# Shorter layer-norm refinement chain, reordered routing-slot steps and a deeper unroll of the expert tile loops

A Trainium2 kernel in raw Bass, reviewed for correctness before it was run.

## The reference

~~~python
import numpy as np
import jax
import jax.numpy as jnp
def _softmax(x, axis=-1):
    return jax.nn.softmax(x, axis=axis)
def _gelu(x):
    return jax.nn.gelu(x, approximate=True)
def _silu(x):
    return jax.nn.silu(x)
def _sigmoid(x):
    return jax.nn.sigmoid(x)
def _layernorm(x, axis=-1, eps=1e-05):
    m = jnp.mean(x, axis=axis, keepdims=True)
    v = jnp.var(x, axis=axis, keepdims=True)
    return (x - m) / jnp.sqrt(v + eps)
def _scatter_add(tgt, idx, src, axis=0):
    return tgt.at[idx].add(src)
def _segment_sum(src, seg, n):
    return jax.ops.segment_sum(src, seg, n)
kernel_name = 'mk_decoder_postln_d1_seqx_r4_22f595'
def setup_inputs(seed: int=0):
    np.random.seed(seed)
    _w = jnp.asarray
    def _rec_inputs():
        import jax
        import jax.numpy as jnp
        _rk = jax.random.key(seed)
        x = -0.0003929 + 0.9999 * jax.random.normal(jax.random.fold_in(_rk, 1), (8, 256, 256), jnp.float32)
        _lenS = 256 - jax.random.randint(jax.random.fold_in(_rk, 7), (8,), 0, max(1, 256 // 4) + 1, jnp.int32)
        _lenS2 = 77 - jax.random.randint(jax.random.fold_in(_rk, 8), (8,), 0, max(1, 77 // 4) + 1, jnp.int32)
        _ctx_768P = jax.random.normal(jax.random.fold_in(_rk, 11), (8, 16, 192), jnp.float32)
        _ctx_768c = jax.random.dirichlet(jax.random.fold_in(_rk, 511), 0.3 * jnp.ones((16,), jnp.float32), (8, 77))
        _ctx_768t = jnp.einsum('bsk,bkd->bsd', _ctx_768c, _ctx_768P)
        _ctx_768t = _ctx_768t * jax.lax.rsqrt(jnp.mean(jnp.square(_ctx_768t)) + 1e-12) * 0.953939
        ctx_768 = -7.36909e-05 + 0.999899 * (_ctx_768t + 0.3 * jax.random.normal(jax.random.fold_in(_rk, 611), (8, 77, 192), jnp.float32))
        return (x, ctx_768)
    x, ctx_768 = _rec_inputs()
    def _L0_attn_setup():
        import jax, jax.numpy as jnp
        import numpy as np
        import math
        D_MODEL = 256
        N_HEADS = 16
        D_HEAD = D_MODEL // N_HEADS
        WINDOW = 64
        SCALE = 1.0 / math.sqrt(D_HEAD)
        def _window_mask(seq_len: int) -> jnp.ndarray:
            i = jnp.arange(seq_len)[:, None]
            j = jnp.arange(seq_len)[None, :]
            allowed = (j <= i) & (j > i - WINDOW)
            return jnp.where(allowed, 0.0, -jnp.inf).astype(jnp.float32)
        key = jax.random.key(seed)
        kx, kqkv, kout = jax.random.split(key, 3)
        x = jax.random.normal(kx, (2, 512, D_MODEL), dtype=jnp.float32)
        lim_qkv = math.sqrt(6.0 / (D_MODEL + 3 * D_MODEL))
        W_qkv = jax.random.uniform(kqkv, (D_MODEL, 3 * D_MODEL), dtype=jnp.float32, minval=-lim_qkv, maxval=lim_qkv)
        lim_out = math.sqrt(6.0 / (D_MODEL + D_MODEL))
        W_out = jax.random.uniform(kout, (D_MODEL, D_MODEL), dtype=jnp.float32, minval=-lim_out, maxval=lim_out)
        return {'x': x, 'W_qkv': W_qkv, 'W_out': W_out}
    _L0_attn_all = _L0_attn_setup()
    _L0_attn_in = {k: v for k, v in _L0_attn_all.items() if k in ('W_qkv', 'W_out')}
    del _L0_attn_all
    def _L0_xattn_setup():
        import jax, jax.numpy as jnp
        import numpy as np
        IMG_DIM, TXT_DIM, HID = (256, 192, 256)
        B, LQ, LK = (8, 512, 512)
        key = jax.random.key(seed)
        ks = jax.random.split(key, 8)
        s_img = 1.0 / np.sqrt(IMG_DIM)
        s_txt = 1.0 / np.sqrt(TXT_DIM)
        return {'image_features': jax.random.normal(ks[0], (B, LQ, IMG_DIM), jnp.float32), 'text_features': jax.random.normal(ks[1], (B, LK, TXT_DIM), jnp.float32), 'Wq': jax.random.uniform(ks[2], (IMG_DIM, HID), jnp.float32, -s_img, s_img), 'bq': jax.random.uniform(ks[3], (HID,), jnp.float32, -s_img, s_img), 'Wk': jax.random.uniform(ks[4], (TXT_DIM, HID), jnp.float32, -s_txt, s_txt), 'bk': jax.random.uniform(ks[5], (HID,), jnp.float32, -s_txt, s_txt), 'Wv': jax.random.uniform(ks[6], (TXT_DIM, HID), jnp.float32, -s_txt, s_txt), 'bv': jax.random.uniform(ks[7], (HID,), jnp.float32, -s_txt, s_txt)}
    _L0_xattn_all = _L0_xattn_setup()
    _L0_xattn_in = {k: v for k, v in _L0_xattn_all.items() if k in ('Wq', 'bq', 'Wk', 'bk', 'Wv', 'bv')}
    del _L0_xattn_all
    def _L0_ffn_setup():
        import jax, jax.numpy as jnp
        import numpy as np
        DMODEL = 256
        N_EXPERTS = 32
        EXPERT_SIZE = 128
        N_HEADS = 4
        WEIGHT_SCALE = 1.0
        key = jax.random.key(seed)
        k0, k1, k2, k3 = jax.random.split(key, 4)
        x = jax.random.normal(k0, (2, 512, DMODEL), dtype=jnp.float32)
        expert_sel = jax.random.normal(k1, (N_EXPERTS, DMODEL), dtype=jnp.float32) * DMODEL ** (-0.5)
        keys = jax.random.normal(k2, (N_EXPERTS, DMODEL, EXPERT_SIZE), dtype=jnp.float32) * DMODEL ** (-0.5)
        values = jax.random.normal(k3, (N_EXPERTS, EXPERT_SIZE, DMODEL), dtype=jnp.float32) * (N_EXPERTS * EXPERT_SIZE) ** (-0.5)
        return {'x': x, 'expert_sel': expert_sel, 'keys': keys, 'values': values}
    _L0_ffn_all = _L0_ffn_setup()
    _L0_ffn_in = {k: v for k, v in _L0_ffn_all.items() if k in ('expert_sel', 'keys', 'values')}
    del _L0_ffn_all
    return {'x': x, 'ctx_768': ctx_768, 'L0_attn_W_qkv': _L0_attn_in['W_qkv'], 'L0_attn_W_out': _L0_attn_in['W_out'], 'L0_xattn_Wq': _L0_xattn_in['Wq'], 'L0_xattn_bq': _L0_xattn_in['bq'], 'L0_xattn_Wk': _L0_xattn_in['Wk'], 'L0_xattn_bk': _L0_xattn_in['bk'], 'L0_xattn_Wv': _L0_xattn_in['Wv'], 'L0_xattn_bv': _L0_xattn_in['bv'], 'L0_ffn_expert_sel': _L0_ffn_in['expert_sel'], 'L0_ffn_keys': _L0_ffn_in['keys'], 'L0_ffn_values': _L0_ffn_in['values']}
def reference(x, ctx_768, L0_attn_W_qkv, L0_attn_W_out, L0_xattn_Wq, L0_xattn_bq, L0_xattn_Wk, L0_xattn_bk, L0_xattn_Wv, L0_xattn_bv, L0_ffn_expert_sel, L0_ffn_keys, L0_ffn_values):
    import jax
    import jax.numpy as jnp
    def _L0_attn_ref(x, W_qkv, W_out):
        import jax, jax.numpy as jnp
        import numpy as np
        import math
        D_MODEL = 256
        N_HEADS = 16
        D_HEAD = D_MODEL // N_HEADS
        WINDOW = 64
        SCALE = 1.0 / math.sqrt(D_HEAD)
        def _window_mask(seq_len: int) -> jnp.ndarray:
            i = jnp.arange(seq_len)[:, None]
            j = jnp.arange(seq_len)[None, :]
            allowed = (j <= i) & (j > i - WINDOW)
            return jnp.where(allowed, 0.0, -jnp.inf).astype(jnp.float32)
        B, S, _ = x.shape
        qkv = x @ W_qkv
        qkv = qkv.reshape(B, S, 3, N_HEADS, D_HEAD)
        qkv = jnp.transpose(qkv, (2, 0, 3, 1, 4))
        q, k, v = (qkv[0], qkv[1], qkv[2])
        scores = jnp.einsum('bhsd,bhtd->bhst', q, k) * SCALE
        scores = scores + _window_mask(S)[None, None]
        weights = jax.nn.softmax(scores, axis=-1)
        out = jnp.einsum('bhst,bhtd->bhsd', weights, v)
        out = jnp.transpose(out, (0, 2, 1, 3)).reshape(B, S, D_MODEL)
        return out @ W_out
    def _L0_xattn_ref(image_features, text_features, Wq, bq, Wk, bk, Wv, bv):
        import jax, jax.numpy as jnp
        import numpy as np
        IMG_DIM, TXT_DIM, HID = (256, 192, 256)
        B, LQ, LK = (8, 512, 512)
        query = jnp.einsum('bqi,ih->bqh', image_features, Wq) + bq
        key = jnp.einsum('bkt,th->bkh', text_features, Wk) + bk
        value = jnp.einsum('bkt,th->bkh', text_features, Wv) + bv
        scale = 1.0 / jnp.sqrt(jnp.asarray(HID, query.dtype))
        scores = jnp.einsum('bqh,bkh->bqk', query, key) * scale
        weights = jax.nn.softmax(scores, axis=-1)
        attended = jnp.einsum('bqk,bkh->bqh', weights, value)
        return attended
    def _L0_ffn_ref(x, expert_sel, keys, values):
        import jax, jax.numpy as jnp
        import numpy as np
        DMODEL = 256
        N_EXPERTS = 32
        EXPERT_SIZE = 128
        N_HEADS = 4
        WEIGHT_SCALE = 1.0
        B, S, D = x.shape
        xt = x.reshape(-1, D)
        N = xt.shape[0]
        sel_logits = jnp.einsum('nd,ed->ne', xt, expert_sel)
        gates = jax.nn.sigmoid(sel_logits)
        sel_val, sel_idx = jax.lax.top_k(gates, N_HEADS)
        gate_full = jnp.zeros_like(gates).at[jnp.arange(N)[:, None], sel_idx].set(sel_val)
        scores = jax.nn.relu(jnp.einsum('nd,edf->nef', xt, keys))
        scores = scores * gate_full[:, :, None]
        out = jnp.einsum('nef,efv->nv', scores, values)
        return out.reshape(B, S, -1)
    x = _layernorm(x + _L0_attn_ref(x, L0_attn_W_qkv, L0_attn_W_out), axis=-1)
    x = _layernorm(x + _L0_xattn_ref(x, ctx_768, L0_xattn_Wq, L0_xattn_bq, L0_xattn_Wk, L0_xattn_bk, L0_xattn_Wv, L0_xattn_bv), axis=-1)
    x = _layernorm(x + _L0_ffn_ref(x, L0_ffn_expert_sel, L0_ffn_keys, L0_ffn_values), axis=-1)
    return x
_drawn_inputs = setup_inputs
def setup_inputs(seed=0):
    import zlib
    import numpy as np
    out = dict(_drawn_inputs(seed))
    spreads = {}
    factors = {'L0_xattn_bq': 5.093, 'L0_xattn_bk': 8.0}
    for name, (base, spread) in spreads.items():
        noise = np.random.default_rng([zlib.crc32(name.encode()), seed]).standard_normal(out[name].shape)
        drawn = base * np.exp(spread * noise) if base else spread * noise
        out[name] = jnp.asarray(drawn.astype(out[name].dtype))
    for name, factor in factors.items():
        out[name] = (out[name] * factor).astype(out[name].dtype)
    return out
~~~

## The kernel before

This version passed the check below.

Parts that the change does not touch are left out, as marked.

~~~python
from contextlib import ExitStack
import concourse.bass as bass
from concourse import mybir
F32 = mybir.dt.float32
BF16 = mybir.dt.bfloat16
I32 = mybir.dt.int32
U32 = mybir.dt.uint32
ALU = mybir.AluOpType
ACT = mybir.ActivationFunctionType
AX = mybir.AxisListType
P = 128
NEG = -1.0e30
MAGIC = 12582912.0
LN_EPS = 1e-5
def decoder_layer(nc, x, ctx_in, w_qkv, w_out, wq, bq, wk, bk, wv, bv, expert_sel, keys, values, out, rows_dram, parts_dram):
    B, S, D = x.shape
    LK, TXT = ctx_in.shape[1:]
    NE, _, ES = keys.shape
    TOPK, HEADS, DH, WIN = 4, 16, 16, 64
    DC = D // P
    TB = S // P
    NT = B * TB
    PAIRS = HEADS // 2
    HC = HEADS // DC
    GP = PAIRS // DC
    NQ = S // WIN
    NG = NQ * DC
    SG = 3
    VC = 2 * DH + 1
    TXT2 = TXT - P
    ROW = D + 2
    SEG = P + B * S
    NTILES = B * S * TOPK // P + NE
    NP2 = NTILES // 2
    RING = 4
    TABLE_STEPS = 14
    PAD_ID = 1 << 20
    with ExitStack() as stack:
        def sb(name, shape, dt=F32):
            return stack.enter_context(nc.sbuf_tensor(name, shape, dt))
        def ps(name):
            return stack.enter_context(nc.psum_tensor(name, [P, 512], F32))
        def sem(name):
            return stack.enter_context(nc.semaphore(name))
        ident = sb("ident", [P, P])
        ident_bf = sb("ident_bf", [P, P], BF16)
        mask = sb("mask", [P, GP, P], BF16)
        mask0 = sb("mask0", [P, GP, WIN], BF16)
        earlier = sb("earlier", [P, P], BF16)
        ones_bf = sb("ones_bf", [P, P], BF16)
        zeros = sb("zeros", [P, NE])
        e_index = sb("e_index", [P, TB * TOPK, NE])
        e_start = sb("e_start", [P, TB, NE])
        row_id = sb("row_id", [P, TB, TOPK], I32)
        eps_col = sb("eps_col", [P, 1])
        pad_rows = sb("pad_rows", [P, ROW])
        wqkv_sb = sb("wqkv_sb", [P, DC, 3 * D])
        wo_sb = sb("wo_sb", [P, 2, D])
        wq_sb = sb("wq_sb", [P, DC, D])
# ... lines 60 to 113 left out
        onehot = sb("onehot", [P, TB * TOPK, NE])
        picked = sb("picked", [P, TB, NE], BF16)
        so_far = sb("so_far", [P, NE], BF16)
        place = sb("place", [P, TB, NE])
        prod = sb("prod", [P, TB * TOPK, NE])
# ... lines 119 to 126 left out
        JOBS = ["xt", "q", "k", "v", "at", "op", "x2t", "x1t", "lg", "cq", "rk", "cs", "p2t", "co"]
        LATE = {**{j: 0 for j in ("xt", "q", "k", "v")},
# ... lines 129 to 140 left out
        chain_p = sem("chain_p")
        ln1_step = sem("ln1_step")
        ln2_step = sem("ln2_step")
        topk_step = sem("topk_step")
        slot_step = sem("slot_step")
        ln3_step = sem("ln3_step")
        stats_done = sem("stats_done")
        row_id_done = sem("row_id_done")
# ... lines 149 to 174 left out
        picked_done = sem("picked_done")
        slots_done = sem("slots_done")
        scattered = sem("scattered")
        pads_in = sem("pads_in")
# ... lines 179 to 220 left out
        PR = 4
        QT = 4
# ... lines 223 to 226 left out
        st3 = sb("st3", [P, NT, 6])
        mv3 = sb("mv3", [P, NT, 2])
        ln3 = sb("ln3", [P, 7, NT])
        parts_in = [sem(f"parts_in{i}") for i in range(PR)]
        half_done = sem("half_done")
# ... lines 232 to 245 left out
        def bank_free(eng, job, b):
# ... lines 247 to 249 left out
            w(eng, freed[last], min(count, B) if isinstance(b, int) else count)
        class Steps:
            def __init__(self, eng, s, per):
                self.eng, self.sem, self.per = eng, s, per
# ... lines 254 to 271 left out
        def _(sp):
# ... lines 273 to 311 left out
            EB = NE // B
# ... lines 313 to 329 left out
            experts_of(1)
            with sp.Fori(2, B - 1) as b:
                next_x(b + 1)
                spread(b)
# ... lines 334 to 351 left out
            for k in range(RING):
                rows_of(k, k)
            with sp.Fori(1, NP2 // RING) as m:
                for k in range(RING):
                    rows_of(m * RING + k, k)
            for k in range(RING):
                w(sp, y_sent[k], 32 * (NP2 // RING))
            parts = parts_dram.rearrange("(t p k) d -> t p k d", p=P, k=TOPK)
            def parts_of(t, k):
                w(sp, half_done, t - PR + 1)
                sp.dma_start(parts_sb[k], parts[bass.ds(t, 1)].rearrange("a p k d -> (a p) k d")).then_inc(parts_in[k], 16)
            for k in range(PR):
                parts_of(k, k)
            with sp.Fori(1, NT // PR) as m:
                for k in range(PR):
                    parts_of(m * PR + k, k)
# ... lines 368 to 376 left out
        def _(pool):
# ... lines 378 to 403 left out
            link(pool.memset(zeros[:], 0.0))
            link(pool.memset(so_far[:], 0.0))
            link(pool.memset(eps_col[:], LN_EPS))
            link(pool.iota(e_index[:], pattern=[[0, TB * TOPK], [1, NE]], base=0, channel_multiplier=0,
                           allow_small_or_imprecise_dtypes=True))
# ... lines 409 to 418 left out
            def scatter(b):
                w(pool, slots_done, b + 1)
                for t in range(TB):
                    for k in range(TOPK):
                        n = t * TOPK + k
                        pool.indirect_dma_start(rows_dram, bass.IndirectOffsetOnAxis(ap=slot_of(b)[:, n:n + 1], axis=0),
                                                xs_of(b)[:, t, k, :], None).then_inc(scattered, 16)
            with pool.Fori(0, B - 1) as b:
                scatter(b)
            scatter(B - 1)
            def send(i, k):
                w(pool, y_copied, i + 1)
                for j in range(2):
                    pool.indirect_dma_start(parts_dram, bass.IndirectOffsetOnAxis(ap=id_gate[k][:, j, 0:1].bitcast(U32), axis=0),
                                            yb[k][:, j, :], None, bounds_check=B * S * TOPK - 1,
                                            oob_is_err=False).then_inc(y_sent[k], 16)
            with pool.Fori(0, NP2 // RING) as m:
                for k in range(RING):
                    send(m * RING + k, k)
            def halves(t, k, m):
                w(pool, parts_in[k], m * 16 + 16)
                w(pool, sum_step, t - k % 2 - 2)
                pool.tensor_tensor(out=half[k // 2][:, k % 2, :, :], in0=parts_sb[k][:, 0:2, :], in1=parts_sb[k][:, 2:4, :],
                                   op=ALU.add).then_inc(half_done, 1)
            for k in range(PR):
                halves(k, k, 0)
            with pool.Fori(1, NT // PR) as m:
                for k in range(PR):
                    halves(m * PR + k, k, m)
        @block.tensor
        def _(pe):
            HB = B // 2
# ... lines 451 to 536 left out
            def round_(b, front, tail, late):
# ... lines 538 to 593 left out
                for g in range(3, NG):
# ... lines 595 to 608 left out
                    if late and g == 5:
                        bank_free(pe, "rk", b)
                        pe.wait_ge(picked_done, t2 + 1)
                        o = job_bank["rk"]
                        pe.matmul(o[:, 0:NE], earlier[:], picked[:, 0, :], start=True, stop=False)
                        pe.matmul(o[:, 0:NE], ones_bf[:], so_far[:], start=False, stop=True)
                        pe.matmul(o[:, NE:2 * NE], earlier[:], picked[:, 1, :], start=True, stop=False)
                        pe.matmul(o[:, NE:2 * NE], ones_bf[:], picked[:, 0, :], start=False, stop=False)
                        pe.matmul(o[:, NE:2 * NE], ones_bf[:], so_far[:], start=False, stop=True).then_inc(done["rk"], 1)
                    if not tail:
                        continue
# ... lines 620 to 634 left out
                        bank_free(pe, "p2t", b)
                        w(pe, freed["cs"], t1 + 1)
                        for t in range(TB):
                            last = pe.transpose(job_bank["p2t"][0:LK, t * P:t * P + P], p2[:, t, :], ident[:])
                        last.then_inc(done["p2t"], 1)
                    if g == 7:
                        bank_free(pe, "co", b)
                        pe.wait_ge(freed["p2t"], t1 + 1)
                        for t in range(TB):
                            last = pe.matmul(job_bank["co"][:, t * D:t * D + D], p2t[:, t, :],
                                             v2[:, bass.ds(t1, 1), :].rearrange("k a d -> k (a d)"), start=True, stop=True)
                        last.then_inc(done["co"], 1)
            pe.wait_ge(ident_ready, 1)
            round_(0, True, False, False)
            pe.wait_ge(ctx_added, B)
            pe.wait_ge(weights_in, 16 * (2 + PAIRS))
            round_(1, True, True, False)
            round_(2, True, True, True)
            with pe.Fori(3, B) as b:
                round_(b, True, True, True)
            round_(B, False, True, True)
            round_(B + 1, False, False, True)
            pe.wait_ge(freed["rk"], B)
            pe.wait_ge(slots_done, B)
            pe.matmul(bank_o[:, 0:NE], ones_bf[:], so_far[:], start=True, stop=True).then_inc(counted, 1)
            pe.wait_ge(table_step, TABLE_STEPS)
            pe.transpose(bank_s[0][0:1, 0:NTILES], tile_col[0:NTILES, 0:1], ident[0:NTILES, 0:NTILES])
            pe.transpose(bank_s[1][0:1, 0:NTILES], tile_col[0:NTILES, 1:2], ident[0:NTILES, 0:NTILES]).then_inc(turned, 1)
            pe.wait_ge(tables, 2)
            pe.wait_ge(experts_in, 16 * 12)
            bank_x, bank_h, bank_y = bank_s, [bank_t, bank_m[0]], bank_m[1:]
            def tiles(s, k):
                if not isinstance(s, int) or s < NP2:
                    i, u = s, k % 2
                    pe.wait_ge(xg_in[k], (s - k) * 8 + 32)
                    w(pe, gx_copied, i - 1)
                    for j in range(2):
                        for c in range(DC):
                            last = pe.transpose(bank_x[u][:, (j * DC + c) * P:(j * DC + c) * P + P],
                                                xg[k][:, j, c * P:c * P + P], ident[:])
                    last.then_inc(gx_done, 1)
                if not isinstance(s, int) or 1 <= s <= NP2:
                    i, u = s - 1, (k + 1) % 2
                    pe.wait_ge(gx_copied, i + 1)
                    pe.wait_ge(weights_ready, i + 1)
                    w(pe, h_ready, i - 1)
                    for j in range(2):
                        for c in range(DC):
                            last = pe.matmul(bank_h[u][:, j * P:j * P + P],
                                             expert_keys[u][:].rearrange("p j (c f) -> p j c f", c=DC)[:, j, c, :],
                                             xgt[u][:, j, c, :], start=(c == 0), stop=(c == DC - 1))
                    last.then_inc(h_done, 1)
                if not isinstance(s, int) or 2 <= s <= NP2 + 1:
                    i, u = s - 2, k % 2
                    pe.wait_ge(h_ready, i + 1)
                    w(pe, y_copied, i - 1)
                    for j in range(2):
                        last = pe.matmul(bank_y[u][:, j * D:j * D + D], ht[u][:, j, :],
                                         expert_values[(k - 2) % RING][:, j, :], start=True, stop=True)
                    last.then_inc(y_done, 1)
            for s in range(RING):
                tiles(s, s)
            with pe.Fori(1, NP2 // RING) as m:
                for k in range(RING):
                    tiles(m * RING + k, k)
            for s in range(NP2, NP2 + 2):
                tiles(s, s % RING)
        @block.scalar
        def _(act):
            def exps(b, g):
                kw = keys_of(g // DC)[1]
                n = b * NG + g
                act.wait_ge(sub_done, n + 1)
                act.activation(pb[g % SG][:, 0:GP * kw], pb[g % SG][:, 0:GP * kw], ACT.Exp, scale=DH ** -0.5)\
                    .then_inc(exp_done, 1)
            def probs_copy(b, g):
                kw = keys_of(g // DC)[1]
                n = b * NG + g
                act.wait_ge(t_done, n + 1)
                w(act, pv_done, n - 1)
                act.activation(pt[g % 2][0:kw, :], bank_t[0:kw, :], ACT.Copy).then_inc(pt_done, 1)
            def evict(job, t, dst, src=None):
                act.wait_ge(done[job], t + 1)
                act.activation(dst, job_bank[job][:, 0:DC * S] if src is None else src, ACT.Copy).then_inc(freed[job], 1)
            def rstd(which, t, mv, buf):
                act.wait_ge(var_done[which], t * TB + TB)
                act.activation(buf[:, 1, :], mv[:, :, 1], ACT.Ln, bias=eps_col[:]).then_inc(ln_done[which], 1)
                act.wait_ge(ln_done[which], t + 1)
                act.activation(buf[:, 2, :], buf[:, 1, :], ACT.Exp, scale=-0.5).then_inc(rstd_done[which], 1)
            def round_(b, front, tail, late):
                t1, t2 = b - 1, b - 2
# ... lines 726 to 780 left out
            round_(2, True, True, True)
            with act.Fori(3, B) as b:
                round_(b, True, True, True)
            round_(B, False, True, True)
# ... lines 785 to 796 left out
            for k in range(RING):
                weights_of(k, k)
            with act.Fori(1, NP2 // RING) as m:
                for k in range(RING):
                    weights_of(m * RING + k, k)
            def last_rstd(q):
                f = slice(QT * q, QT * q + QT)
                act.wait_ge(var3_done, QT * q + QT)
                act.activation(ln3[:, 0, f], mv3[:, f, 1], ACT.Ln, bias=eps_col[:]).then_inc(rstd3_done, 1)
                act.wait_ge(rstd3_done, 2 * q + 1)
                act.activation(ln3[:, 1, f], ln3[:, 0, f], ACT.Exp, scale=-0.5).then_inc(rstd3_done, 1)
            def last_rows(q):
                act.wait_ge(shift_done, q + 1)
                for t in range(QT * q, QT * q + QT):
                    act.activation(x2_all[:, t, :], x2_all[:, t, :], ACT.Identity, scale=ln3[:, 5, t:t + 1],
                                   bias=ln3[:, 6, t:t + 1]).then_inc(out_ready, 1)
            for q in range(NT // QT):
                last_rstd(q)
# ... lines 815 to 817 left out
        def _(dve):
            HB = B // 2
# ... lines 820 to 828 left out
            def add_bias(i):
                dve.wait_ge(ctx_made, i + 1)
                bank = ctx_piece(i)
                if i < B // 2:
                    dve.tensor_tensor(out=v2[:, 2 * i:2 * i + 2, :], in0=bank[0:LK, :].rearrange("k (n d) -> k n d", n=2),
                                      in1=bv_sb[:].unsqueeze(1).broadcast_to([LK, 2, D]), op=ALU.add).then_inc(ctx_added, 1)
                else:
                    c, h = (i - B // 2) // 2, i % 2
                    dve.tensor_scalar(k2t[:, c, h * HB * LK:(h + 1) * HB * LK], bank[:, 0:HB * LK],
                                      bk_sb[:, c:c + 1], None, ALU.add).then_inc(ctx_added, 1)
            def soft_max(b, g):
                kw = keys_of(g // DC)[1]
                n = b * NG + g
                s3 = bank_s[g % SG][:, 0:GP * kw].rearrange("p (a j) -> p a j", a=GP)
                dve.wait_ge(s_ready, n + 1)
                dve.tensor_reduce(mx[g % SG][:], s3, AX.X, ALU.max).then_inc(mx_done, 1)
                w(dve, t_done, n - before(g) + 1)
                dve.wait_ge(mx_done, n + 1)
                dve.tensor_tensor(out=pb[g % SG][:, 0:GP * kw].rearrange("p (a j) -> p a j", a=GP), in0=s3,
                                  in1=mx[g % SG][:].unsqueeze(2).broadcast_to([P, GP, kw]), op=ALU.subtract)\
                    .then_inc(sub_done, 1)
            def normalise(b, g):
                qb, c = g // DC, g % DC
                n = b * NG + g
                o3 = bank_o[:, 0:GP * VC].rearrange("p (a v) -> p a v", a=GP)
                dve.wait_ge(pv_done, n + 1)
                dve.reciprocal(rs[g % 2][:], o3[:, :, 2 * DH]).then_inc(rs_done, 1)
                if g == 0:
                    w(dve, done["at"], b)
                dve.wait_ge(rs_done, n + 1)
                a3 = att[:, qb, c * GP * DH:(c + 1) * GP * DH].rearrange("p (a d) -> p a d", a=GP)
                for h in range(2):
                    q = slice(WIN * h, WIN * h + WIN)
                    dve.tensor_tensor(out=a3[q], in0=o3[q, :, h * DH:h * DH + DH],
                                      in1=rs[g % 2][q].unsqueeze(2).broadcast_to([WIN, GP, DH]), op=ALU.mult)\
                        .then_inc(norm_done, 1)
            ln1 = Steps(dve, ln1_step, TB + 4)
            ln2 = Steps(dve, ln2_step, 2 * TB + 4)
            tk = Steps(dve, topk_step, 10)
            sl = Steps(dve, slot_step, 4)
            def statistics(steps, which, r, st, mv, buf):
                for t in range(TB):
                    ins = dve.bn_stats(st[:, t, :], r[:, t, :])
                    if t == TB - 1:
                        steps.link(ins)
                    else:
                        ins.then_inc(steps.sem, 1)
                        steps.n += 1
                w(dve, steps.sem, steps.base + steps.n)
                for t in range(TB):
                    dve.bn_aggr(mv[:, t, :], st[:, t, :]).then_inc(var_done[which], 1)
            def sharpen(steps, which, t, mv, buf):
                dve.wait_ge(rstd_done[which], t + 1)
                steps.link(dve.tensor_scalar(buf[:, 0, :], mv[:, :, 1], LN_EPS, None, ALU.add))
                steps.link(dve.tensor_tensor(out=buf[:, 3, :], in0=buf[:, 2, :], in1=buf[:, 2, :], op=ALU.mult))
                steps.link(dve.scalar_tensor_tensor(out=buf[:, 4, :], in0=buf[:, 3, :], scalar=-0.5, in1=buf[:, 0, :],
                                                    op0=ALU.mult, op1=ALU.mult))
                steps.link(dve.scalar_tensor_tensor(out=buf[:, 5, :], in0=buf[:, 4, :], scalar=1.5, in1=buf[:, 2, :],
                                                    op0=ALU.add, op1=ALU.mult))
            def out_residual(t1):
                ln1.begin(t1)
                dve.wait_ge(done["op"], t1 + 1)
                dve.wait_ge(xr_in, t1 * 16 + 16)
                dve.tensor_tensor(out=r1[:].rearrange("p t d -> p (t d)"), in0=job_bank["op"][:],
                                  in1=xr[:].rearrange("p t d -> p (t d)"), op=ALU.add).then_inc(freed["op"], 1)
                dve.wait_ge(freed["op"], t1 + 1)
                statistics(ln1, 0, r1, st1, mv1, lnv)
            def layer_norm1(t1):
                sharpen(ln1, 0, t1, mv1, lnv)
                w(dve, done["x1t"], t1)
                for t in range(TB):
                    ins = dve.tensor_scalar(x1[:, t, :], r1[:, t, :], mv1[:, t, 0:1], lnv[:, 5, t:t + 1],
                                            ALU.subtract, ALU.mult)
                    ins.then_inc(x1_done, 1)
                ln1.n += 2
            def cross_max(t1):
                dve.wait_ge(done["cs"], t1 + 1)
                dve.tensor_reduce(cmx[:], job_bank["cs"][:, 0:TB * LK].rearrange("p (t k) -> p t k", t=TB), AX.X,
                                  ALU.max).then_inc(cmx_done, 1)
                dve.wait_ge(cmx_done, t1 + 1)
                dve.tensor_scalar(cneg[:], cmx[:], -(D ** -0.5), None, ALU.mult).then_inc(cneg_done, 1)
            def cross_residual(t1):
                ln2.begin(t1)
                dve.wait_ge(freed["cs"], t1 + 1)
                ln2.link(dve.reciprocal(crec[:], csum[:]))
                dve.wait_ge(done["co"], t1 + 1)
                for t in range(TB):
                    ins = dve.scalar_tensor_tensor(out=r2[:, t, :], in0=job_bank["co"][:, t * D:t * D + D],
                                                   scalar=crec[:, t:t + 1], in1=x1[:, t, :], op0=ALU.mult, op1=ALU.add)
                    if t == TB - 1:
                        ins.then_inc(freed["co"], 1)
                    else:
                        ins.then_inc(ln2.sem, 1)
                        ln2.n += 1
                dve.wait_ge(freed["co"], t1 + 1)
                dve.wait_ge(ln2.sem, ln2.base + ln2.n)
                statistics(ln2, 1, r2, st2, mv2, lnv2)
            def layer_norm2(t2):
                ln2.begin(t2)
                ln2.n = 2 * TB
                sharpen(ln2, 1, t2, mv2, lnv2)
                ln2.end()
                if not isinstance(t2, int) or t2 < B - 1:
                    w(dve, scattered, t2 * (16 * TB * TOPK))
                    w(dve, x2_kept, t2 * 16)
                    w(dve, done["x2t"], t2)
                for t in range(TB):
                    dve.tensor_scalar(xs_of(t2)[:, t, :, 0:D], r2[:, t, :].unsqueeze(1).broadcast_to([P, TOPK, D]),
                                      mv2[:, t, 0:1], lnv2[:, 5, t:t + 1], ALU.subtract, ALU.mult).then_inc(x2_done, 1)
            def top_experts(t2):
                tk.begin(t2)
                dve.wait_ge(freed["lg"], t2 + 1)
                tk.link(dve.tensor_scalar(ex1[:], ex[:], 1.0, None, ALU.add))
                tk.link(dve.reciprocal(gates[:], ex1[:]))
                w(dve, tk.sem, tk.base + tk.n)
# ... lines 944 to 953 left out
                    if t == TB - 1:
                        tk.link(ins)
                    else:
                        ins.then_inc(tk.sem, 1)
                        tk.n += 1
                tk.link(dve.tensor_copy(top_f[:], top_i[:, :, 0:TOPK]))
                tk.link(dve.tensor_tensor(out=onehot[:], in0=e_index[:],
                                          in1=top_f[:].rearrange("p t k -> p (t k)").unsqueeze(2).broadcast_to([P, TB * TOPK, NE]),
                                          op=ALU.is_equal))
                with nc.allow_low_precision("zeros and ones"):
                    dve.tensor_reduce(picked[:], onehot[:].rearrange("p (t k) e -> p t e k", t=TB), AX.X, ALU.add)\
                        .then_inc(picked_done, 1)
                dve.tensor_copy(xs_of(t2)[:, :, :, D + 1:D + 2], top_v[:, :, 0:TOPK].unsqueeze(3)).then_inc(tk.sem, 1)
                tk.n += 1
                tk.link(dve.tensor_copy(xs_of(t2)[:, :, :, D:D + 1].bitcast(I32), row_id[:].unsqueeze(3)))
                dve.tensor_scalar(row_id[:], row_id[:], S * TOPK, None, ALU.add).then_inc(row_id_done, 1)
                tk.end()
            def rows(t2):
                sl.begin(t2)
                dve.wait_ge(done["rk"], t2 + 1)
                dve.tensor_tensor(out=place[:].rearrange("p t e -> p (t e)"), in0=job_bank["rk"][:, 0:TB * NE],
                                  in1=e_start[:].rearrange("p t e -> p (t e)"), op=ALU.add).then_inc(freed["rk"], 1)
                dve.wait_ge(freed["rk"], t2 + 1)
                with nc.allow_low_precision("small whole numbers"):
                    sl.link(dve.tensor_tensor(out=so_far[:], in0=so_far[:], in1=picked[:, 0, :], op=ALU.add))
                    sl.link(dve.tensor_tensor(out=so_far[:], in0=so_far[:], in1=picked[:, 1, :], op=ALU.add))
                sl.link(dve.tensor_tensor(out=prod[:].rearrange("p (t k) e -> p t k e", t=TB),
                                          in0=onehot[:].rearrange("p (t k) e -> p t k e", t=TB),
                                          in1=place[:].unsqueeze(2).broadcast_to([P, TB, TOPK, NE]), op=ALU.mult))
                sl.link(dve.tensor_reduce(slot_f[:], prod[:], AX.X, ALU.add))
                dve.tensor_copy(slot_of(t2)[:], slot_f[:]).then_inc(slots_done, 1)
                sl.end()
            def round_(b, front, tail, late):
                t1, t2 = b - 1, b - 2
                first = isinstance(b, int) and b == 0
                if tail:
                    normalise(t1, NG - 3)
                    normalise(t1, NG - 2)
                if front:
                    dve.wait_ge(done["k"], b + 1)
                    dve.tensor_copy(kt[:].rearrange("p c s -> p (c s)"), job_bank["k"][:]).then_inc(freed["k"], 1)
                if tail:
                    normalise(t1, NG - 1)
                if front:
                    if first:
                        dve.wait_ge(consts, 1)
                    dve.wait_ge(done["v"], b + 1)
                    w(dve, vw_in, b * 32)
                    dve.tensor_copy(vw[:, 0:TB, :, 0:2 * DH],
                                    job_bank["v"][:].rearrange("p (t a v) -> p t a v", t=TB, a=PAIRS)).then_inc(freed["v"], 1)
                if first:
                    keep_context()
                if late:
                    layer_norm2(t2)
                if front:
# ... lines 1009 to 1039 left out
            round_(2, True, True, True)
            with dve.Fori(3, B) as b:
                round_(b, True, True, True)
            round_(B, False, True, True)
            round_(B + 1, False, False, True)
            tb = Steps(dve, table_step, TABLE_STEPS)
            tb.begin(0)
            dve.wait_ge(counted, 1)
            counts = bank_o[:, 0:NE]
            tb.link(dve.tensor_scalar(tiles_of[:], counts, (P - 1) / 2, 1.0 / P, ALU.add, ALU.mult))
            tb.link(dve.tensor_scalar(tiles_of[:], tiles_of[:], MAGIC, None, ALU.add))
            tb.link(dve.tensor_scalar(tiles_of[:], tiles_of[:], MAGIC, None, ALU.subtract))
            tb.link(dve.tensor_tensor_scan(tiles_end[:], tiles_of[:], zeros[:], 0.0, ALU.add, ALU.add))
            tb.link(dve.tensor_scalar(ended[:], tiles_end[:], tile_no[:, 0:1], None, ALU.is_le))
            tb.link(dve.tensor_tensor(out=tiles_of[:], in0=tiles_end[:], in1=tiles_of[:], op=ALU.subtract))
            tb.link(dve.tensor_scalar(tiles_of[:], tiles_of[:], tile_no[:, 0:1], None, ALU.is_le))
            tb.link(dve.tensor_tensor(out=its_expert[:], in0=tiles_of[:], in1=ended[:], op=ALU.subtract))
            tb.link(dve.tensor_tensor(out=tile_at[:], in0=counts, in1=e_start[:, 0, :], op=ALU.add))
            tb.link(dve.scalar_tensor_tensor(out=tile_at[:], in0=tiles_end[:], scalar=-float(P), in1=tile_at[:],
                                             op0=ALU.mult, op1=ALU.add))
            tb.link(dve.scalar_tensor_tensor(out=tile_row[:], in0=tile_at[:], scalar=tile_no[:, 1:2], in1=its_expert[:],
                                             op0=ALU.add, op1=ALU.mult))
            tb.link(dve.tensor_tensor(out=tile_exp[:], in0=e_index[:, 0, :], in1=its_expert[:], op=ALU.mult))
            tb.link(dve.tensor_reduce(tile_col[:, 0:1], tile_row[:], AX.X, ALU.add))
            tb.link(dve.tensor_reduce(tile_col[:, 1:2], tile_exp[:], AX.X, ALU.add))
            tb.end()
            dve.wait_ge(turned, 1)
            dve.tensor_copy(row_tab[:], bank_s[0][0:1, 0:NTILES]).then_inc(tables, 1)
            dve.tensor_copy(exp_tab[:], bank_s[1][0:1, 0:NTILES]).then_inc(tables, 1)
            def tiles(s, k):
                u = k % 2
                if not isinstance(s, int) or s < NP2:
                    dve.wait_ge(gx_done, s + 1)
                    w(dve, h_done, s - 1)
                    dve.tensor_copy(xgt[u].rearrange("p j c f -> p (j c f)"), bank_s[u][:]).then_inc(gx_copied, 1)
                if not isinstance(s, int) or 1 <= s <= NP2:
                    i, u = s - 1, (k + 1) % 2
                    dve.wait_ge(h_done, i + 1)
                    w(dve, y_done, i - 1)
                    dve.tensor_scalar(ht[u][:].rearrange("p j t -> p (j t)"), [bank_t, bank_m[0]][u][:, 0:2 * P], 0.0, None,
                                      ALU.max).then_inc(h_ready, 1)
                if not isinstance(s, int) or s >= 2:
                    i, q = s - 2, (k - 2) % RING
                    dve.wait_ge(y_done, i + 1)
                    w(dve, ids_kept, i + 1)
                    for j in range(2):
                        ins = dve.tensor_scalar(yb[q][:, j, :], bank_m[1 + k % 2][:, j * D:j * D + D], id_gate[q][:, j, 1:2], None,
                                                ALU.mult)
                    ins.then_inc(y_copied, 1)
                if not isinstance(s, int) or s < NP2:
                    dve.wait_ge(xg_in[k], (s - k) * 8 + 32)
                    w(dve, y_sent[k], (s - k) * 8)
                    dve.tensor_copy(id_gate[k][:].bitcast(I32), xg[k][:, :, D:D + 2].bitcast(I32)).then_inc(ids_kept, 1)
            for s in range(RING):
                tiles(s, s)
            with dve.Fori(1, NP2 // RING) as m:
                for k in range(RING):
                    tiles(m * RING + k, k)
            for s in range(NP2, NP2 + 2):
                tiles(s, s % RING)
            l3 = Steps(dve, ln3_step, 4)
            def sums(t):
                par = t // 2 % 2
                dve.wait_ge(half_done, t + 2)
                dve.tensor_tensor(out=quarter[par][:], in0=half[par][:, :, 0, :], in1=half[par][:, :, 1, :], op=ALU.add)\
                    .then_inc(sum_step, 1)
                dve.wait_ge(sum_step, t + 1)
                dve.tensor_tensor(out=x2_all[:, t:t + 2, :], in0=quarter[par][:], in1=x2_all[:, t:t + 2, :], op=ALU.add)\
                    .then_inc(sum_step, 1)
                dve.wait_ge(sum_step, t + 2)
                for i in range(t, t + 2):
                    dve.bn_stats(st3[:, i, :], x2_all[:, i, :]).then_inc(stats_done, 1)
            def variance(q):
                dve.wait_ge(stats_done, QT * q + QT)
                for t in range(QT * q, QT * q + QT):
                    dve.bn_aggr(mv3[:, t, :], st3[:, t, :]).then_inc(var3_done, 1)
            def scale_and_shift(q):
                f = slice(QT * q, QT * q + QT)
                l3.begin(q)
                dve.wait_ge(var3_done, QT * q + QT)
                dve.wait_ge(rstd3_done, 2 * q + 2)
                l3.link(dve.tensor_scalar(ln3[:, 2, f], mv3[:, f, 1], LN_EPS, None, ALU.add))
                l3.link(dve.tensor_tensor(out=ln3[:, 3, f], in0=ln3[:, 1, f], in1=ln3[:, 1, f], op=ALU.mult))
                l3.link(dve.scalar_tensor_tensor(out=ln3[:, 4, f], in0=ln3[:, 3, f], scalar=-0.5, in1=ln3[:, 2, f],
                                                 op0=ALU.mult, op1=ALU.mult))
                l3.link(dve.scalar_tensor_tensor(out=ln3[:, 5, f], in0=ln3[:, 4, f], scalar=1.5, in1=ln3[:, 1, f],
                                                 op0=ALU.add, op1=ALU.mult))
                l3.end()
                dve.scalar_tensor_tensor(out=ln3[:, 6, f], in0=mv3[:, f, 0], scalar=-1.0, in1=ln3[:, 5, f],
                                         op0=ALU.mult, op1=ALU.mult).then_inc(shift_done, 1)
            dve.wait_ge(x2_kept, 16 * B)
            for q in range(NT // QT):
                for t in range(QT * q, QT * q + QT, 2):
                    sums(t)
                variance(q)
                if q > 0:
                    scale_and_shift(q - 1)
            scale_and_shift(NT // QT - 1)
            dve.wait_ge(shift_done, NT // QT)
            for t in range(NT - QT, NT):
                dve.tensor_scalar(x2_all[:, t, :], x2_all[:, t, :], ln3[:, 5, t:t + 1], ln3[:, 6, t:t + 1],
                                  ALU.mult, ALU.add).then_inc(last_ready, 1)
_INS = ["x", "ctx_768", "L0_attn_W_qkv", "L0_attn_W_out", "L0_xattn_Wq", "L0_xattn_bq", "L0_xattn_Wk", "L0_xattn_bk",
        "L0_xattn_Wv", "L0_xattn_bv", "L0_ffn_expert_sel", "L0_ffn_keys", "L0_ffn_values"]
def kernel(**inputs):
    import numpy as np
    import concourse.bacc as bacc
    from concourse.bass_utils import run_bass_kernel_spmd as run
    nc = bacc.Bacc("TRN2", target_bir_lowering=False, num_devices=1)
    arrays, args = {}, []
    for name in _INS:
        a = np.ascontiguousarray(inputs[name])
        arrays[f"in_{name}"] = a
        args.append(nc.dram_tensor(f"in_{name}", a.shape, mybir.dt.from_np(a.dtype), kind="ExternalInput").ap())
    b, s, d = inputs["x"].shape
    n_experts = inputs["L0_ffn_expert_sel"].shape[0]
    out = nc.dram_tensor("out", (b, s, d), F32, kind="ExternalOutput").ap()
    rows = nc.dram_tensor("rows", (n_experts * (P + b * s), d + 2), F32, kind="Internal").ap()
    parts = nc.dram_tensor("parts", (b * s * 4, d), F32, kind="Internal").ap()
# ... lines 1159 to 1162 left out
~~~

## The change

The change trims Vector work in the decoder layer. The Newton refinement of each layer norm's reciprocal square root drops from four dependent steps to three by fusing the epsilon add with the first multiply. In the routing step the slot numbers are produced before the running expert counts are updated, so the scatter can start earlier, and the Tensor engine's final count waits on the step semaphore instead. The Tensor and Vector expert-tile loops are unrolled eight deep to halve their back edges, while the buffer ring stays at four.

~~~diff
--- before.py
+++ after.py
@@ -32,8 +32,9 @@
     SEG = P + B * S
     NTILES = B * S * TOPK // P + NE
     NP2 = NTILES // 2
     RING = 4
+    UNROLL = 2 * RING
     TABLE_STEPS = 14
     PAD_ID = 1 << 20
     with ExitStack() as stack:
         def sb(name, shape, dt=F32):
@@ -654,9 +655,9 @@
                 round_(b, True, True, True)
             round_(B, False, True, True)
             round_(B + 1, False, False, True)
             pe.wait_ge(freed["rk"], B)
-            pe.wait_ge(slots_done, B)
+            pe.wait_ge(slot_step, 4 * B)
             pe.matmul(bank_o[:, 0:NE], ones_bf[:], so_far[:], start=True, stop=True).then_inc(counted, 1)
             pe.wait_ge(table_step, TABLE_STEPS)
             pe.transpose(bank_s[0][0:1, 0:NTILES], tile_col[0:NTILES, 0:1], ident[0:NTILES, 0:NTILES])
             pe.transpose(bank_s[1][0:1, 0:NTILES], tile_col[0:NTILES, 1:2], ident[0:NTILES, 0:NTILES]).then_inc(turned, 1)
@@ -691,13 +692,13 @@
                     for j in range(2):
                         last = pe.matmul(bank_y[u][:, j * D:j * D + D], ht[u][:, j, :],
                                          expert_values[(k - 2) % RING][:, j, :], start=True, stop=True)
                     last.then_inc(y_done, 1)
-            for s in range(RING):
-                tiles(s, s)
-            with pe.Fori(1, NP2 // RING) as m:
-                for k in range(RING):
-                    tiles(m * RING + k, k)
+            for s in range(UNROLL):
+                tiles(s, s % RING)
+            with pe.Fori(1, NP2 // UNROLL) as m:
+                for k in range(UNROLL):
+                    tiles(m * UNROLL + k, k % RING)
             for s in range(NP2, NP2 + 2):
                 tiles(s, s % RING)
         @block.scalar
         def _(act):
@@ -861,10 +862,10 @@
                     q = slice(WIN * h, WIN * h + WIN)
                     dve.tensor_tensor(out=a3[q], in0=o3[q, :, h * DH:h * DH + DH],
                                       in1=rs[g % 2][q].unsqueeze(2).broadcast_to([WIN, GP, DH]), op=ALU.mult)\
                         .then_inc(norm_done, 1)
-            ln1 = Steps(dve, ln1_step, TB + 4)
-            ln2 = Steps(dve, ln2_step, 2 * TB + 4)
+            ln1 = Steps(dve, ln1_step, TB + 3)
+            ln2 = Steps(dve, ln2_step, 2 * TB + 3)
             tk = Steps(dve, topk_step, 10)
             sl = Steps(dve, slot_step, 4)
             def statistics(steps, which, r, st, mv, buf):
                 for t in range(TB):
@@ -878,11 +879,11 @@
                 for t in range(TB):
                     dve.bn_aggr(mv[:, t, :], st[:, t, :]).then_inc(var_done[which], 1)
             def sharpen(steps, which, t, mv, buf):
                 dve.wait_ge(rstd_done[which], t + 1)
-                steps.link(dve.tensor_scalar(buf[:, 0, :], mv[:, :, 1], LN_EPS, None, ALU.add))
-                steps.link(dve.tensor_tensor(out=buf[:, 3, :], in0=buf[:, 2, :], in1=buf[:, 2, :], op=ALU.mult))
-                steps.link(dve.scalar_tensor_tensor(out=buf[:, 4, :], in0=buf[:, 3, :], scalar=-0.5, in1=buf[:, 0, :],
+                steps.link(dve.scalar_tensor_tensor(out=buf[:, 3, :], in0=mv[:, :, 1], scalar=LN_EPS, in1=buf[:, 2, :],
+                                                    op0=ALU.add, op1=ALU.mult))
+                steps.link(dve.scalar_tensor_tensor(out=buf[:, 4, :], in0=buf[:, 3, :], scalar=-0.5, in1=buf[:, 2, :],
                                                     op0=ALU.mult, op1=ALU.mult))
                 steps.link(dve.scalar_tensor_tensor(out=buf[:, 5, :], in0=buf[:, 4, :], scalar=1.5, in1=buf[:, 2, :],
                                                     op0=ALU.add, op1=ALU.mult))
             def out_residual(t1):
@@ -973,16 +974,16 @@
                 dve.wait_ge(done["rk"], t2 + 1)
                 dve.tensor_tensor(out=place[:].rearrange("p t e -> p (t e)"), in0=job_bank["rk"][:, 0:TB * NE],
                                   in1=e_start[:].rearrange("p t e -> p (t e)"), op=ALU.add).then_inc(freed["rk"], 1)
                 dve.wait_ge(freed["rk"], t2 + 1)
-                with nc.allow_low_precision("small whole numbers"):
-                    sl.link(dve.tensor_tensor(out=so_far[:], in0=so_far[:], in1=picked[:, 0, :], op=ALU.add))
-                    sl.link(dve.tensor_tensor(out=so_far[:], in0=so_far[:], in1=picked[:, 1, :], op=ALU.add))
                 sl.link(dve.tensor_tensor(out=prod[:].rearrange("p (t k) e -> p t k e", t=TB),
                                           in0=onehot[:].rearrange("p (t k) e -> p t k e", t=TB),
                                           in1=place[:].unsqueeze(2).broadcast_to([P, TB, TOPK, NE]), op=ALU.mult))
                 sl.link(dve.tensor_reduce(slot_f[:], prod[:], AX.X, ALU.add))
                 dve.tensor_copy(slot_of(t2)[:], slot_f[:]).then_inc(slots_done, 1)
+                with nc.allow_low_precision("small whole numbers"):
+                    sl.link(dve.tensor_tensor(out=so_far[:], in0=so_far[:], in1=picked[:, 0, :], op=ALU.add))
+                    sl.link(dve.tensor_tensor(out=so_far[:], in0=so_far[:], in1=picked[:, 1, :], op=ALU.add))
                 sl.end()
             def round_(b, front, tail, late):
                 t1, t2 = b - 1, b - 2
                 first = isinstance(b, int) and b == 0
@@ -1089,16 +1090,16 @@
                 if not isinstance(s, int) or s < NP2:
                     dve.wait_ge(xg_in[k], (s - k) * 8 + 32)
                     w(dve, y_sent[k], (s - k) * 8)
                     dve.tensor_copy(id_gate[k][:].bitcast(I32), xg[k][:, :, D:D + 2].bitcast(I32)).then_inc(ids_kept, 1)
-            for s in range(RING):
-                tiles(s, s)
-            with dve.Fori(1, NP2 // RING) as m:
-                for k in range(RING):
-                    tiles(m * RING + k, k)
+            for s in range(UNROLL):
+                tiles(s, s % RING)
+            with dve.Fori(1, NP2 // UNROLL) as m:
+                for k in range(UNROLL):
+                    tiles(m * UNROLL + k, k % RING)
             for s in range(NP2, NP2 + 2):
                 tiles(s, s % RING)
-            l3 = Steps(dve, ln3_step, 4)
+            l3 = Steps(dve, ln3_step, 3)
             def sums(t):
                 par = t // 2 % 2
                 dve.wait_ge(half_done, t + 2)
                 dve.tensor_tensor(out=quarter[par][:], in0=half[par][:, :, 0, :], in1=half[par][:, :, 1, :], op=ALU.add)\
@@ -1117,11 +1118,11 @@
                 f = slice(QT * q, QT * q + QT)
                 l3.begin(q)
                 dve.wait_ge(var3_done, QT * q + QT)
                 dve.wait_ge(rstd3_done, 2 * q + 2)
-                l3.link(dve.tensor_scalar(ln3[:, 2, f], mv3[:, f, 1], LN_EPS, None, ALU.add))
-                l3.link(dve.tensor_tensor(out=ln3[:, 3, f], in0=ln3[:, 1, f], in1=ln3[:, 1, f], op=ALU.mult))
-                l3.link(dve.scalar_tensor_tensor(out=ln3[:, 4, f], in0=ln3[:, 3, f], scalar=-0.5, in1=ln3[:, 2, f],
+                l3.link(dve.scalar_tensor_tensor(out=ln3[:, 3, f], in0=mv3[:, f, 1], scalar=LN_EPS, in1=ln3[:, 1, f],
+                                                 op0=ALU.add, op1=ALU.mult))
+                l3.link(dve.scalar_tensor_tensor(out=ln3[:, 4, f], in0=ln3[:, 3, f], scalar=-0.5, in1=ln3[:, 1, f],
                                                  op0=ALU.mult, op1=ALU.mult))
                 l3.link(dve.scalar_tensor_tensor(out=ln3[:, 5, f], in0=ln3[:, 4, f], scalar=1.5, in1=ln3[:, 1, f],
                                                  op0=ALU.add, op1=ALU.mult))
                 l3.end()
~~~

## The check

The check is the build for the chip, then a run in the instruction-level simulator with its race detector on. The run must end, and the outputs must be finite and agree with the reference within bounds. The ways it can end:

A. it passes
B. a data race: two accesses to the same memory (SBUF, PSUM or DRAM) that nothing orders, a PSUM bank conflict among them
C. a semaphore race: a wait that different increments can meet, or an increment or clear that is not ordered with a wait and can change what the wait sees
D. deadlock or hang: instructions wait on each other for ever, whether the build finds the cycle, the simulator stops, or the run times out
E. NaN or inf turns up in an output or on the way
F. wrong values: finite, but they differ from the reference by more than the check allows
G. a read of memory that was never written or still holds another tile's data, or an access out of bounds
H. the build refuses the kernel: no space, an operand or instruction that the hardware rules do not allow, or a check of the builder such as low-precision accumulation
I. the chip stops the program with an error

## The review, before the run

**so_far (highest risk).** DVE writes it in `rows`; PE reads it in the `rk` matmuls and once more in the final `counted` matmul.
- Write after read: DVE still runs `dve.wait_ge(done["rk"], t2 + 1)` before touching `so_far`. The last matmul of that group carries the increment, so PE has finished reading.
- Next round's read: PE waits `picked_done, t2 + 1` for its own t2. DVE raises that in the following `top_experts`, after both `sl.link` adds.
- The body of `Steps.link` is left out. It must wait after the instruction, because the old code read `slot_f` right after `sl.link(dve.tensor_reduce(slot_f...))` with no other wait. The VectorE page of the Trainium skill says program order alone does not make that safe.
- Final read: `slots_done` now fires before the adds, so the old wait would have been too early. The new wait is `pe.wait_ge(slot_step, 4 * B)`. Each `rows` call makes four links (prod, reduce, two adds) and t2 runs 0..7, giving 32 = 4·8. It is met only after the last add, and only DVE raises this semaphore in the code shown.

**picked, slot_f, prod.** `picked` is rewritten by the next `top_experts`, after the linked adds have been waited for. `prod` is consumed by a linked reduce. The slot copy still follows the linked reduce, and the scatter still waits on `slots_done`. The scatter needs nothing from `so_far`.

**bank_o before the final count.** PE no longer waits on `slots_done`. However, `slot_step` at 32 is later in the same DVE stream, so every `normalise` read of `bank_o` still lies behind it.

**Step counts.**
- ln1: `statistics` adds 2 and `sharpen` now adds 3, so 5 = TB + 3.
- ln2: reciprocal 1, residual 1, statistics 2, sharpen 3, so 7 = 2·TB + 3. `ln2.n = 2 * TB` in `layer_norm2` is still 4.
- l3: 3 links against `per` 3.
- `ln1.n += 2` comes after the last use of `n` before the next `begin`, and was inert before as well.
- A stale absolute wait on `ln1_step`, `ln2_step` or `ln3_step` in omitted code would break, but none is visible.

**Refinement arithmetic.** With y the estimate, row 3 becomes (var+eps)·y, row 4 is −0.5·row3·y, and row 5 is (row4+1.5)·y. This is the same Newton step up to rounding. Shapes agree: `mv[:, :, 1]` and `buf[:, 2, :]` are both [P, 2], and the final norm's are [P, 4]. Row 0 of `buf` and row 2 of `ln3` are no longer written, and no shown code reads them from DVE. ACT writes its own `ln3[:, 0, f]` before reading it. `mv` is ready because `rstd_done` follows ACT's wait on `var_done`. ACT's next write of row 2 waits for a later `var_done`, behind the linked read.

**Unroll.** NTILES = 64 + 32 = 96 and NP2 = 48, so 48 / 8 = 6 with no remainder. The static part covers s = 0..7, the loop m = 1..5 covers 8..47, and the tail covers 48 and 49. Every call passes `k % RING`, so ring slots and bank parity match the old ones.
- s = 5, k = 1: `(s - k) * 8 + 32` = 64, the second load of slot 1.
- `w(dve, y_sent[k], (s - k) * 8)` = 32, the first send from that slot.
- In the loop, s = 13, k = 1 gives 128, the fourth load.

SP, Pool and ACT keep loops of four, but they meet PE and DVE only through counts in s, which are unchanged. The larger body is still modest beside the decoder-round loops.

**Build rules.** Both bf16 adds remain under `allow_low_precision`. The fused ops use an immediate scalar and two SBUF inputs starting at partition 0.

**Numerics.** Only last-bit changes enter the routing logits. A flip of a near tie in the top four is possible but improbable.

The place that deserves the least trust is the moved `so_far` update with its replacement wait, and its count closes exactly.

Chances: A 91%, B 3%, C 1%, D 1.5%, E 0.3%, F 1.5%, G 0.5%, H 1%, I 0.2%.

Forecast: A

## The result

The version passed the check.

## An earlier try

An earlier version of this change failed with a data race:

~~~text
RaceCondition: Single-core race (core 0)
READ(so_far) without proper synchronization with prior op WRITE(so_far) which is DVE instruction #685, but this READ is only synchronized with DVE instructions through #684.
Prior Instruction I-3841 : DVE TensorTensor out=[dt.bfloat16@so_far_set:[[32, 128], [1, 32]]] in=[dt.bfloat16@so_far_set:[[32, 128], [1, 32]], dt.bfloat16@picked_set:[[64, 128], [1, 32]]] op=AluOpType.add  update:S[slot_step]++1
Current Instruction I-1930 :  PE Matmult wait:S[slots_done]>=8 out=[dt.float32@bank_o_set:[[512, 128], [1, 32]]] in=[dt.bfloat16@so_far_set:[[32, 128], [1, 32]], dt.bfloat16@ones_bf_set:[[128, 128], [1, 128]]] start_tensor_calc=True stop_tensor_calc=True tile_size=(128, 128) tile_position=(0, 0)  update:S[counted]++1
~~~

From that version to this one:

~~~diff
--- before.py
+++ after.py
@@ -650,19 +650,19 @@
             pe.wait_ge(ctx_added, B)
             pe.wait_ge(weights_in, 16 * (2 + PAIRS))
             round_(1, True, True, False)
             round_(2, True, True, True)
             with pe.Fori(3, B) as b:
                 round_(b, True, True, True)
             round_(B, False, True, True)
             round_(B + 1, False, False, True)
             pe.wait_ge(freed["rk"], B)
-            pe.wait_ge(slots_done, B)
+            pe.wait_ge(slot_step, 4 * B)
             pe.matmul(bank_o[:, 0:NE], ones_bf[:], so_far[:], start=True, stop=True).then_inc(counted, 1)
             pe.wait_ge(table_step, TABLE_STEPS)
             pe.transpose(bank_s[0][0:1, 0:NTILES], tile_col[0:NTILES, 0:1], ident[0:NTILES, 0:NTILES])
             pe.transpose(bank_s[1][0:1, 0:NTILES], tile_col[0:NTILES, 1:2], ident[0:NTILES, 0:NTILES]).then_inc(turned, 1)
             pe.wait_ge(tables, 2)
             pe.wait_ge(experts_in, 16 * 12)
             bank_x, bank_h, bank_y = bank_s, [bank_t, bank_m[0]], bank_m[1:]
             def tiles(s, k):
                 if not isinstance(s, int) or s < NP2:
~~~

## Which parts matter

Each of these was run through the same check:

- the change without its part at lines 658 to 699 (from `pe.wait_ge(slots_done, B)`) of the kernel before: failed with a data race ("RaceCondition: Single-core race (core 0) / READ(so_far) without proper synchronization with prior op WRITE(so_far) which is DVE instruction #685, but this READ is only synchronized with DVE instructions through #684. / Prior Instruction I-3681 : DVE TensorTensor out=[dt.bfloat16@so_far_set:[[32, 128], [1, 32]]] in=[dt.bfloat16@so_far_set:[[32, 128], [1, 32]], dt.bfloat16@picked_set:[[64, 128], [1, 32]]] op=AluOpType.add  update:S[slot_step]++1")
- the change without its part at lines 865 to 866 (from `ln1 = Steps(dve, ln1_step, TB + 4)`) of the kernel before: was refused by the build ("AssertionError: (7, 8) /   line 1041, in _: round_(2, True, True, True) /   line 1008, in round_: layer_norm2(t2)")

## Why

**Final count of `so_far`.** This place decided between passing and failing. In `rows`, the line `dve.tensor_copy(slot_of(t2)[:], slot_f[:]).then_inc(slots_done, 1)` now stands before the two `so_far` adds. A `slots_done` of 8 therefore shows that the eighth round's slots are ready, and says nothing about that round's adds.

PE reads `so_far` in `pe.matmul(bank_o[:, 0:NE], ones_bf[:], so_far[:], ...)`, now behind `pe.wait_ge(slot_step, 4 * B)`. Each `rows` call links four instructions: the product, the reduce and two adds. Eight calls give 32, so the value 32 arrives only with the last add.

The earlier try kept `wait:S[slots_done]>=8` on that matmul and failed. A `so_far` add was DVE instruction #685, and the read was synchronized only through #684. Leaving out the part with this wait gave the same race. That part also holds PE's unroll, but the earlier try differs from the passing version in the wait alone, so the wait is the cause.

**`so_far` between rounds.** DVE does not overwrite it until `dve.wait_ge(done["rk"], t2 + 1)`, and the last `rk` matmul carries that increment. PE's next read waits on `pe.wait_ge(picked_done, t2 + 1)`, which DVE raises in the next round's `top_experts`, after this round's adds. Only the final read has no later `picked_done` to lean on, which fits the race appearing there.

**Step counts.** Removing one link from `sharpen` changes the increments per trip.
- ln2: reciprocal 1, residual 1, statistics 2, sharpen 3, making 7 = `2 * TB + 3`. With the old declarations the build refused with `AssertionError: (7, 8)` in `layer_norm2`.
- ln1: statistics 2, sharpen 3, making 5 = `TB + 3`. The left-out run got past round 1 with ln1 still at `TB + 4`, and `layer_norm1` has no `end()`. Nothing shown checks ln1's count at build. A per of 6 against five increments would likely make later waits too high; not run alone.
- l3: three links against a declared 3. A mismatch there was not run.

**Refinement.** Row 3 is now (var + eps)·y, row 4 is −0.5·row3·y, and row 5 is (row4 + 1.5)·y. This is the old step with its products regrouped. Had row 4 kept `in1=buf[:, 0, :]`, it would have read a row that no code shown still writes; not run.

**Unroll.** NP2 is 48, so `NP2 // UNROLL` is 6 with no remainder. Static code covers 0 to 7, the loop covers 8 to 47, and the tail covers 48 and 49. Passing `k % RING` keeps the four-slot arithmetic. At s = 13 the slot is 1, `(s - k) * 8 + 32` is 128 for that slot's fourth load, and the `y_sent` wait of 96 covers its three earlier sends. An unroll such as 20, which does not divide 48, would have skipped tiles; not run.

**Not settled.** No run isolates either unroll, the refinement or the l3 count. They rest on the passing run and the arithmetic above. The body of `Steps` is left out, so its use of the declared count is inferred from its callers and the assertion.

## On a chip

The ScalarE page of the Trainium skill says exp comes from spline tables with measured errors up to 165 ULP, and the shortened refinement starts from an Ln and Exp pair. Whether the simulator gives the same bits as the chip, and so the same choice at near ties in the top four experts, is shown nowhere.

## The review in hindsight

The review was right, and the deciding step was "`slots_done` now fires before the adds, so the old wait would have been too early", followed by the count 32 = 4·8. The earlier try failed on exactly that read, with the old wait still in place.

Its ln2 count of 7 matches the first number in the build's assertion when the old declaration is kept.

It could have separated the step counts more sharply. ln2 is checked by `ln2.end()`, while no `end()` for ln1 appears in the code shown, so before the run ln1's declared number rested, as far as the shown code goes, on the hand count. "The larger body is still modest" was stated without a count.

## What to carry to other kernels

When a producer's instructions are reordered around a semaphore increment, list every waiter on that semaphore and ask which earlier writes and reads each one was relying on. The intended consumer may be served sooner while another reader loses its ordering. When a step is removed from a counted chain, recount the declared total and every absolute wait, and find out which counts the builder actually asserts.
